# A change to a kernel

A Trainium2 kernel in Tile. Each change is traced through the code before it is run; then its result is given, and at the end why.

## The inputs

The reference program's inputs, by name, type and shape:

~~~text
L0_attn_x: float32 [8, 256, 128]
L0_attn_in_w: float32 [256, 128]
L0_attn_in_b: float32 [256]
L0_attn_conv_w: float32 [256, 1, 4]
L0_attn_conv_b: float32 [256]
L0_attn_xp_w: float32 [32, 256]
L0_attn_xp_b: float32 [32]
L0_attn_out_w: float32 [128, 16]
L0_attn_out_b: float32 [128]
L0_ffn_w1_w: float32 [512, 128]
L0_ffn_w1_s: float32 [512]
L0_ffn_w2_w: float32 [512, 128]
L0_ffn_w2_s: float32 [512]
L0_ffn_h1_w: float32 [512, 512]
L0_ffn_h1_s: float32 [512]
L0_ffn_h2_w: float32 [512, 512]
L0_ffn_h2_s: float32 [512]
L0_ffn_w3_w: float32 [128, 512]
L0_ffn_w3_s: float32 [128]
L1_attn_wq: float32 [128, 1024]
L1_attn_wk: float32 [128, 1024]
L1_attn_wv: float32 [128, 1024]
L1_attn_wo: float32 [1024, 128]
L1_attn_W1: float32 [16, 64, 64]
L1_attn_b1: float32 [16, 1, 64]
L1_attn_theta: float32 [16, 64, 1]
L1_attn_theta_bias: float32 [16, 1, 1]
L1_attn_alpha: float32 [64]
L1_attn_gamma: float32 [16, 1, 64]
L1_attn_beta: float32 [16, 1, 64]
L1_ffn_gate_w: float32 [8, 128]
L1_ffn_gate_b: float32 [8]
L1_ffn_w1: float32 [8, 128, 512]
L1_ffn_b1: float32 [8, 512]
L1_ffn_w2: float32 [8, 512, 128]
L1_ffn_b2: float32 [8, 128]
L1_ffn_sw1: float32 [128, 512]
L1_ffn_sb1: float32 [512]
L1_ffn_sw2: float32 [512, 128]
L1_ffn_sb2: float32 [128]
~~~

## The kernel

This version passes the check below.

~~~python
from contextlib import ExitStack
import numpy as np
import concourse.bacc as bacc
import concourse.bass as bass
import concourse.tile as tile
from concourse import mybir
from concourse._compat import with_exitstack
from concourse.bass_utils import run_bass_kernel_spmd
from concourse.masks import make_identity
F32 = mybir.dt.float32
AF = mybir.ActivationFunctionType
ALU = mybir.AluOpType
AX = mybir.AxisListType
P = 128
B, S, D = 8, 256, 128
NS = 16
DI = 256
FF = 512
H, HD, K = 16, 64, 64
HH = H // 2
NCH = S // K
NBP = B // 2
HC = H * HD
E = 8
NE = E + 1
TB = NBP * P
NT = NCH * NBP
NJ = 2 * B * S // P + E - 1
GJ = 3
NG = NJ // GJ
CAP = B * S
NXG = E * CAP + (NJ - 2 * B * S // P) * P
SLOTS = (0, 2, 3, 5, 1, 4)
EARLY, ROUTE = 8, 5
FFN = ((0, 8), (1, 8), (2, 8), (3, 8), (4, 2))
SHARED = ((5, 2), (13, 2), (14, 4), (15, 4), (16, 4))
ROUTED = ((6, 6), (7, 6), (8, 6), (9, 6), (10, 6), (11, 6), (12, 4))
FETCHES = ((13, 8), (14, 8), (15, 8), (16, 8))
C_EW2, C_EB1, C_EB2 = FF, 2 * FF, 2 * FF + 4
NEW = C_EB2 + D
I32 = mybir.dt.int32
C_INB, C_CW, C_CB = 0, 2, 10
C_W1S, C_W2S, C_H1S, C_H2S = 12, 16, 20, 24
C_ALPHA, C_INVK = 28, 29
NCOL = C_INVK + 1
R_XPB, R_OUTB, R_GB = 0, 32, 160
NRA = 184
R_B1, R_BE = 0, HC
R_G, R_TH = 0, HC
@with_exitstack
def tile_two_layers(ctx: ExitStack, tc: tile.TileContext, t: dict, out: bass.AP):
    nc = tc.nc
    const = ctx.enter_context(tc.tile_pool(name="const", bufs=1))
    small = ctx.enter_context(tc.tile_pool(name="small", bufs=2))
    ps1 = ctx.enter_context(tc.tile_pool(name="ps1", bufs=4, space=bass.MemoryType.PSUM))
    ps2 = ctx.enter_context(tc.tile_pool(name="ps2", bufs=2, space=bass.MemoryType.PSUM))
    side = {}
    side_ctx = ExitStack()
    side["ffn"] = side_ctx.enter_context(tc.tile_pool(name="ffn", bufs=1, side="right"))
    def bank(name):
        return ps1.tile([P, 512], F32, tag="bank", name=name)
    def two_banks(name):
        return ps2.tile([P, 2, 512], F32, tag="two", name=name)
    def resident(name, shape):
        return const.tile(shape, F32, tag=name, name=name)
    def resident_i(name, shape):
        return const.tile(shape, I32, tag=name, name=name)
    def load(name, shape, pool=const):
        sb = pool.tile(shape, F32, tag=name, name=name)
        nc.sync.dma_start(out=sb, in_=t[name])
        return sb
    ident = resident("ident", [P, P])
    make_identity(nc, ident)
    neg_half = resident("neg_half", [P, H])
    nc.gpsimd.memset(neg_half, -0.5)
    block_ones = resident("block_ones", [P, P])
    nc.gpsimd.memset(block_ones, 0.0)
    nc.gpsimd.memset(block_ones[0:64, 0:64], 1.0)
    nc.gpsimd.memset(block_ones[64:128, 64:128], 1.0)
    earlier = resident("earlier", [P, P])
    nc.gpsimd.memset(earlier, 1.0)
    nc.gpsimd.affine_select(
        out=earlier, in_=earlier, compare_op=ALU.is_gt, fill=0.0, base=0, pattern=[[1, P]],
        channel_multiplier=-1,
    )
    all_ones = resident("all_ones", [P, P])
    nc.gpsimd.memset(all_ones, 1.0)
    restart = resident("restart", [P, E, NBP])
    nc.gpsimd.memset(restart, 1.0)
    nc.gpsimd.memset(restart[:, :, 0:1], 0.0)
    rank = resident("rank", [P, E])
    room = resident("room", [P, E])
    free = resident("free", [P, E])
    for e in range(E):
        nc.gpsimd.memset(rank[:, e : e + 1], float(E - e))
        nc.gpsimd.memset(room[:, e : e + 1], float(e * CAP))
        nc.gpsimd.memset(free[:, e : e + 1], float(e * CAP))
    x1 = [resident(f"x1_{n}", [P, NBP, D]) for n in range(NCH)]
    xnT = [resident(f"xnT_{n}", [P, NBP, P]) for n in range(NCH)]
    xg_dram = tc.dram_tile([NXG, D], F32, name="xg_dram")
    yg_dram = tc.dram_tile([NJ * P, D], F32, name="yg_dram")
    turn = []
    def transfer(**what):
        ins = nc.gpsimd.indirect_dma_start(**what).ins
        tc.add_manual_dep(
            ins, turn[0].name,
            mybir.DependencyInfo(mybir.DependencyClass.NoSync, mybir.DependencyReason.DATA),
            reason="in turn",
        )
        return ins
    def rsqrt(dst, src, scale, eps, width):
        v = small.tile([P, H], F32, tag="rs_v", name="rs_v")
        nc.gpsimd.tensor_scalar(v[:, :width], src, scale, eps, ALU.mult, ALU.add)
        turn[:] = [nc.gpsimd.tensor_tensor(dst, v[:, :width], neg_half[:, :width], ALU.pow).ins]
    pending = []
    def later(f):
        pending.append(f)
    def flush():
        now, pending[:] = pending[:], []
        for f in now:
            f()
    def flush_all():
        while pending:
            flush()
    def ln_stats(src):
        st = small.tile([P, NBP, 6], F32, tag="ln_st", name="ln_st")
        mv = small.tile([P, NBP, 2], F32, tag="ln_mv", name="ln_mv")
        for i in range(NBP):
            nc.vector.bn_stats(st[:, i, :], src[:, i, :])
            nc.vector.bn_aggr(mv[:, i, :], st[:, i, :])
        rstd = small.tile([P, NBP], F32, tag="ln_r", name="ln_r")
        rsqrt(rstd, mv[:, :, 1], 1.0, 1e-5, NBP)
        return mv, rstd
    def ln_apply_T(src, stats, xn, dstT):
        mv, rstd = stats
        pt = bank("ln_pt").rearrange("p (i q) -> p i q", i=NBP)
        for i in range(NBP):
            nc.vector.tensor_scalar(
                xn[:, i, :], src[:, i, :], mv[:, i, 0:1], rstd[:, i : i + 1], ALU.subtract, ALU.mult
            )
            nc.tensor.transpose(pt[:, i, :], xn[:, i, :], ident)
        nc.scalar.copy(dstT, pt)
    ffn = side["ffn"]
    nc.sync.dma_start(out=x1[0], in_=t["x"][0])
    cols = load("cols", [P, NCOL])
    w1 = load("w1", [P, FF], ffn)
    w2 = load("w2", [P, FF], ffn)
    rows_a = resident("rows_a", [P, NRA])
    nc.sync.dma_start(out=rows_a, in_=t["rows_a"].partition_broadcast(P))
    slot = resident_i("slot", [P, NT, 2])
    slot_f = resident("slot_f", [P, NT, 2])
    wgt = resident("wgt", [P, NT, 2])
    eta = resident("eta", [P, NCH, NBP, H])
    te = resident("te", [P, 1])
    kc = resident("kc", [P, D])
    gw = resident("gw", [P, E + H])
    ready = []
    def scatter(tt, k, rows):
        ins = transfer(
            out=xg_dram,
            out_offset=bass.IndirectOffsetOnAxis(ap=slot[:, tt, k : k + 1], axis=0),
            in_=rows,
            in_offset=None,
        )
        tc.declare_no_dep(ins, group="scatter", reason="distinct rows")
        tc.add_to_no_dep_group("scatter", ins)
    def ffn_steps(n):
        s = {}
        def first(m):
            if m == 0:
                s["g"] = ffn.tile([P, 4, TB], F32, tag="g", name="g", bufs=2)
            ms = slice(m * P, (m + 1) * P)
            p1 = bank("p1")
            nc.tensor.matmul(p1, lhsT=w1[:, ms], rhs=xnT[n], start=True, stop=True)
            p2 = bank("p2")
            nc.tensor.matmul(p2, lhsT=w2[:, ms], rhs=xnT[n], start=True, stop=True)
            gs = ffn.tile([P, TB], F32, tag="gs", name="gs", bufs=2)
            nc.scalar.activation(gs, p1, AF.Silu, scale=cols[:, C_W1S + m : C_W1S + m + 1])
            later(
                lambda: nc.vector.scalar_tensor_tensor(
                    s["g"][:, m, :], p2, cols[:, C_W2S + m : C_W2S + m + 1], gs, ALU.mult, ALU.mult
                )
            )
        def hidden(w, c, src, dst, m):
            if m == 0:
                s[dst] = ffn.tile([P, 4, TB], F32, tag="g", name=dst, bufs=2)
            pm = bank("pm")
            for k in range(4):
                nc.tensor.matmul(
                    pm, lhsT=w[:, k, m * P : (m + 1) * P], rhs=s[src][:, k, :],
                    start=(k == 0), stop=(k == 3),
                )
            nc.scalar.activation(s[dst][:, m, :], pm, AF.Gelu, scale=cols[:, c + m : c + m + 1])
        def mix(half):
            if half == 0:
                s["po"] = bank("po0")
                nc.tensor.matmul(
                    s["po"], lhsT=ysp[:, n].rearrange("p x k -> p (x k)"),
                    rhs=out_w.rearrange("p b d -> p (b d)"), start=True, stop=False,
                )
            for bp in (2 * half, 2 * half + 1):
                for k in range(4):
                    nc.tensor.matmul(
                        s["po"][:, bp * D : (bp + 1) * D], lhsT=s["g2"][:, k, bp * P : (bp + 1) * P],
                        rhs=w3[:, k, :], start=False, stop=(bp == NBP - 1 and k == 3),
                    )
            if half == 1:
                later(residual)
        def residual():
            nc.vector.tensor_tensor(
                x1[n], x1[n], s["po"].rearrange("p (b d) -> p b d", b=NBP), ALU.add
            )
            s["stats"] = ln_stats(x1[n])
            later(norm)
        def norm():
            s["xn"] = const.tile([P, NBP, D], F32, tag="xn1", name="xn1")
            ln_apply_T(x1[n], s["stats"], s["xn"], xnT[n])
            nc.gpsimd.tensor_tensor(x1[n], x1[n], kc[:, None, :].to_broadcast([P, NBP, D]), ALU.add)
            later(gates)
        def gates():
            s["pg"] = bank("pg")[:, : NBP * (E + H)].rearrange("p (b c) -> p b c", b=NBP)
            for bp in range(NBP):
                nc.tensor.matmul(s["pg"][:, bp, :], lhsT=xnT[n][:, bp, :], rhs=gw, start=True, stop=True)
            later(scores)
        def scores():
            sg = small.tile([P, NBP, E + H], F32, tag="sg", name="sg")
            nc.vector.tensor_tensor(
                sg, s["pg"], rows_a[:, None, R_GB : R_GB + E + H].to_broadcast([P, NBP, E + H]), ALU.add
            )
            nc.scalar.activation(sg, sg, AF.Sigmoid)
            later(lambda: rates(sg))
        def rates(sg):
            nc.vector.tensor_scalar(eta[:, n], sg[:, :, E : E + H], te, None, ALU.mult)
            s["s"] = sg[:, :, 0:E]
            work = ffn.tile([P, 7, NBP * E], F32, tag="rt", name="rt")
            s["w"] = [work[:, i, :] for i in range(7)]
            choose(0)
            later(lambda: choose(1))
        def t_e(ap):
            return ap.rearrange("p (t e) -> p t e", e=E)
        def e_t(ap):
            return ap.rearrange("p (e t) -> p e t", e=E)
        mine = slice(n * NBP, (n + 1) * NBP)
        def choose(k):
            shape = [P, NBP, E]
            left = t_e(s["w"][2]) if k else s["s"]
            m = wgt[:, mine, k]
            nc.vector.tensor_reduce(m, left, AX.X, ALU.max)
            eq = t_e(s["w"][k])
            nc.vector.tensor_tensor(eq, left, m.unsqueeze(2).to_broadcast(shape), ALU.is_equal)
            nc.vector.tensor_tensor(eq, eq, rank[:, None, :].to_broadcast(shape), ALU.mult)
            mr = small.tile([P, NBP], F32, tag="tk_mr", name="tk_mr")
            nc.vector.tensor_reduce(mr, eq, AX.X, ALU.max)
            nc.vector.tensor_tensor(eq, eq, mr.unsqueeze(2).to_broadcast(shape), ALU.is_equal)
            if k == 0:
                nc.vector.scalar_tensor_tensor(t_e(s["w"][2]), eq, -4.0, s["s"], ALU.mult, ALU.add)
            else:
                sel = s["w"][3]
                nc.vector.tensor_tensor(sel, s["w"][0], s["w"][1], ALU.add)
                s["pn"] = bank("pn")[:, : 2 * NBP * E].rearrange("p (a c) -> p a c", a=2)
                nc.tensor.matmul(s["pn"][:, 0, :], lhsT=all_ones, rhs=sel, start=True, stop=True)
                nc.tensor.matmul(s["pn"][:, 1, :], lhsT=earlier, rhs=sel, start=True, stop=True)
                later(find_slots)
        def find_slots():
            cnt, upto = e_t(s["w"][4]), e_t(s["w"][5])
            nc.vector.tensor_copy(cnt, t_e(s["pn"][:, 0, :]).rearrange("p t e -> p e t"))
            nc.vector.tensor_tensor_scan(
                s["w"][5], restart.rearrange("p e t -> p (e t)"), s["w"][4], 0.0, ALU.mult, ALU.add
            )
            nc.vector.tensor_tensor(cnt, upto, cnt, ALU.subtract)
            nc.vector.tensor_tensor(cnt, cnt, free.unsqueeze(2).to_broadcast([P, E, NBP]), ALU.add)
            nc.vector.tensor_tensor(free, free, upto[:, :, NBP - 1], ALU.add)
            at = t_e(s["w"][6])
            nc.vector.tensor_tensor(at, cnt.rearrange("p e t -> p t e"), t_e(s["pn"][:, 1, :]), ALU.add)
            for k in range(2):
                best = t_e(s["w"][k])
                nc.vector.tensor_tensor(best, best, at, ALU.mult)
                nc.vector.tensor_reduce(slot_f[:, mine, k], best, AX.X, ALU.add)
            nc.vector.tensor_copy(slot[:, mine, :], slot_f[:, mine, :])
            for bp in range(NBP):
                for k in range(2):
                    ready.append(lambda bp=bp, k=k: scatter(n * NBP + bp, k, s["xn"][:, bp, :]))
        return (
            [lambda m=m: first(m) for m in range(4)]
            + [lambda m=m: hidden(h1w, C_H1S, "g", "g1", m) for m in range(4)]
            + [lambda m=m: hidden(h2w, C_H2S, "g1", "g2", m) for m in range(4)]
            + [lambda half=half: mix(half) for half in range(2)]
        )
    with tc.tile_pool(name="l0", bufs=1) as l0, tc.tile_pool(name="l0b", bufs=2) as l0b:
        for n in range(1, NCH):
            nc.sync.dma_start(out=x1[n], in_=t["x"][n])
        in_w = load("in_w", [P, DI], l0)
        h1w = load("h1", [P, 4, FF], ffn)
        xp_w = l0.tile([P, 2, 2 * NS + 1], F32, tag="xp_w", name="xp_w")
        nc.gpsimd.memset(xp_w[:, :, 2 * NS : 2 * NS + 1], 1.0)
        nc.sync.dma_start(out=xp_w[:, :, 0 : 2 * NS], in_=t["xp_w"])
        h2w = load("h2", [P, 4, FF], ffn)
        nc.sync.dma_start(out=gw[:, 0:E], in_=t["gate_w"])
        wk = load("wk", [P, HC])
        rows_g = l0.tile([P, 2 * HC], F32, tag="rows_g", name="rows_g")
        nc.sync.dma_start(out=rows_g, in_=t["rows_g"].partition_broadcast(P))
        w3 = load("w3", [P, 4, D], ffn)
        w3s = l0.tile([P, D], F32, tag="w3s", name="w3s")
        nc.sync.dma_start(out=w3s, in_=t["w3s"].partition_broadcast(P))
        out_w = ffn.tile([P, NBP, D], F32, tag="out_w", name="out_w")
        nc.gpsimd.memset(out_w, 0.0)
        for par in range(2):
            for bp in range(NBP):
                r = par * 64 + bp * NS
                nc.sync.dma_start(out=out_w[r : r + NS, bp, :], in_=t["out_w"])
        wv = load("wv", [P, HC])
        rows_b = resident("rows_b", [P, 2 * HC])
        nc.sync.dma_start(out=rows_b, in_=t["rows_b"].partition_broadcast(P))
        W0 = load("W1", [P, HH, HD])
        wo = load("wo", [P, HH, D])
        wqT = load("wqT", [P, HH, D], l0)
        headT = load("headT", [P, 2, HH], l0)
        shared_w = resident("shared_w", [P, NEW])
        nc.sync.dma_start(out=shared_w, in_=t["moe_w"][E * P : NE * P, :])
        wq = load("wq", [P, HC])
        zeros = l0.tile([P, D], F32, tag="zeros", name="zeros")
        nc.gpsimd.memset(zeros, 0.0)
        nc.sync.dma_start(
            out=xg_dram.rearrange("(j p) d -> p j d", p=P),
            in_=zeros[:, None, :].to_broadcast([P, NXG // P, D]),
        )
        def layernorm0(n):
            xn = l0b.tile([P, NBP, D], F32, tag="ln_xn", name="ln_xn")
            ln_apply_T(x1[n], ln_stats(x1[n]), xn, xnT[n])
            nc.gpsimd.tensor_tensor(
                x1[n], x1[n], rows_a[:, None, R_OUTB : R_OUTB + D].to_broadcast([P, NBP, D]), ALU.add
            )
        layernorm0(0)
        steps = ffn_steps(0)
        for step in steps[:4]:
            step()
            flush()
        for n in range(1, NCH):
            layernorm0(n)
        hs = []
        for half in range(2):
            hp = l0b.tile([P, B, S + 3], F32, tag="hp", name="hp")
            nc.gpsimd.memset(hp[:, :, 0:3], 0.0)
            for n in range(NCH):
                ph = bank("ph")
                nc.tensor.matmul(
                    ph, lhsT=in_w[:, half * P : (half + 1) * P], rhs=xnT[n], start=True, stop=True
                )
                nc.scalar.activation(
                    hp[:, :, 3 + n * K : 3 + (n + 1) * K],
                    ph.rearrange("p (b k) -> p b k", b=B),
                    AF.Identity,
                    bias=cols[:, C_INB + half : C_INB + half + 1],
                )
            hc = l0.tile([P, B, S], F32, tag=f"hc_{half}", name=f"hc_{half}")
            cw = C_CW + 4 * half
            nc.vector.tensor_scalar(
                hc, hp[:, :, 3 : 3 + S], cols[:, cw + 3 : cw + 4],
                cols[:, C_CB + half : C_CB + half + 1], ALU.mult, ALU.add,
            )
            for j in range(3):
                nc.vector.scalar_tensor_tensor(
                    hc, hp[:, :, j : j + S], cols[:, cw + j : cw + j + 1], hc, ALU.mult, ALU.add
                )
            nc.scalar.activation(hc, hc, AF.Silu)
            hs.append(hc)
        nc.vector.tensor_tensor(
            w3, w3, w3s[:, None, :].to_broadcast([P, 4, D]), ALU.mult
        )
        for step in steps[4:12]:
            step()
        pab = bank("pab").rearrange("p (a j q) -> p a j q", a=2, j=2)
        abT = l0.tile([P, 2, 2, P], F32, tag="abT", name="abT")
        for j in range(2):
            pxp = bank("pxp")[:, : B * (2 * NS + 1)].rearrange("p (b c) -> p b c", b=B)
            for b in range(B):
                for half in range(2):
                    nc.tensor.matmul(
                        pxp[:, b, :], lhsT=hs[half][:, b, j * P : (j + 1) * P], rhs=xp_w[:, half, :],
                        start=(half == 0), stop=(half == 1),
                    )
            xp = l0b.tile([P, B, 2 * NS], F32, tag="xp", name="xp")
            nc.vector.tensor_tensor(
                xp, pxp[:, :, 0 : 2 * NS],
                rows_a[:, None, R_XPB : R_XPB + 2 * NS].to_broadcast([P, B, 2 * NS]), ALU.add,
            )
            ab = l0b.tile([P, 2, 2, NBP, NS], F32, tag="ab", name="ab")
            by_parity = "p (bp par) s -> p par bp s"
            ea = l0b.tile([P, B, NS], F32, tag="ea", name="ea")
            nc.scalar.activation(ea, xp[:, :, 0:NS], AF.Exp)
            nc.scalar.activation(ab[:, 0], ea.rearrange(by_parity, par=2), AF.Exp, scale=-1.0)
            nc.scalar.activation(ea, xp[:, :, NS : 2 * NS], AF.Silu)
            nc.vector.tensor_tensor(
                ea, ea, pxp[:, :, 2 * NS : 2 * NS + 1].to_broadcast([P, B, NS]), ALU.mult
            )
            nc.vector.tensor_copy(ab[:, 1], ea.rearrange(by_parity, par=2))
            for a in range(2):
                nc.tensor.transpose(pab[:, a, j, :], ab[:, a].rearrange("p x y s -> p (x y s)"), ident)
        nc.scalar.copy(abT, pab)
        ys = l0.tile([P, S], F32, tag="ys", name="ys")
        nc.vector.tensor_tensor_scan(
            ys, abT[:, 0].rearrange("p j q -> p (j q)"), abT[:, 1].rearrange("p j q -> p (j q)"),
            0.0, ALU.mult, ALU.add,
        )
        ysp = ffn.tile([P, NCH, 2, K], F32, tag="ysp", name="ysp")
        nc.gpsimd.memset(ysp, 0.0)
        for par in range(2):
            r = slice(par * 64, par * 64 + 64)
            nc.vector.tensor_copy(ysp[r, :, par, :], ys[r, :].rearrange("p (n k) -> p n k", n=NCH))
        th = rows_g[:, R_TH : R_TH + HC]
        nc.vector.tensor_tensor(th, th, wk, ALU.mult)
        nc.vector.tensor_reduce(
            gw[:, E : E + H], th.rearrange("p (h d) -> p h d", h=H), AX.X, ALU.add
        )
        nc.vector.tensor_scalar(
            te, cols[:, C_INVK : C_INVK + 1], cols[:, C_ALPHA : C_ALPHA + 1], 0.0, ALU.add, ALU.max
        )
        nc.vector.tensor_scalar(te, te, 1.0 / HD, None, ALU.mult)
        gam = rows_g[:, R_G : R_G + HC].rearrange("p (h d) -> p h d", h=H)
        beta = rows_b[:, R_BE : R_BE + HC].rearrange("p (h d) -> p h d", h=H)
        gam2 = resident("gam2", [P, H, HD])
        nc.gpsimd.tensor_tensor(wv, wv, wk, ALU.subtract)
        nc.gpsimd.tensor_tensor(wv, wv, rows_g[:, R_G : R_G + HC], ALU.mult)
        nc.gpsimd.tensor_tensor(gam2, gam, gam, ALU.mult)
        nc.gpsimd.tensor_tensor(beta, beta, gam, ALU.mult)
        B0 = rows_b[:, R_B1 : R_B1 + HC].rearrange("p (h d) -> p h d", h=H)
        for src, groups in ((W0, HH), (B0, H)):
            m = small.tile([P, H], F32, tag="cmean", name="cmean")[:, :groups]
            nc.vector.tensor_reduce(m, src, AX.X, ALU.add)
            nc.vector.tensor_scalar(m, m, 1.0 / HD, None, ALU.mult)
            nc.vector.tensor_tensor(
                src, src, m.unsqueeze(2).to_broadcast([P, groups, HD]), ALU.subtract
            )
        pf = bank("pf")
        for hp in range(HH):
            nc.tensor.matmul(
                pf[:, 0:D], lhsT=wqT[:, hp, :], rhs=wo[:, hp, :], start=(hp == 0), stop=(hp == HH - 1)
            )
        wqo = resident("wqo", [P, D])
        nc.scalar.copy(wqo, pf[:, 0:D])
        bpad = l0.tile([P, HH, P], F32, tag="bpad", name="bpad")
        nc.gpsimd.tensor_copy(bpad, headT[:, 1, :].unsqueeze(2).to_broadcast([P, HH, P]))
        pf2 = bank("pf2")[:, 0:D]
        for hp in range(HH):
            nc.tensor.matmul(
                pf2, lhsT=bpad[:, hp, :], rhs=wo[:, hp, :], start=(hp == 0), stop=(hp == HH - 1)
            )
        nc.vector.scalar_tensor_tensor(kc, shared_w[:, C_EB2:NEW], 0.1, pf2, ALU.mult, ALU.add)
        nc.vector.tensor_tensor(
            wo, wo, headT[:, 0, :].unsqueeze(2).to_broadcast([P, HH, D]), ALU.mult
        )
        for step in steps[12:]:
            step()
        ffn1 = ffn_steps(1)
        flush()
        for step in ffn1[:EARLY]:
            step()
            flush()
        flush_all()
    l1 = ctx.enter_context(tc.tile_pool(name="l1", bufs=1, reuse_waits="tile"))
    l1b = ctx.enter_context(tc.tile_pool(name="l1b", bufs=2, reuse_waits="tile"))
    def open_moe():
        side_ctx.close()
        side["moe"] = ctx.enter_context(tc.tile_pool(name="moe", bufs=2, side="right", reuse_waits="tile"))
    wrow = resident_i("wrow", [P, NJ])
    xrow = resident_i("xrow", [P, NJ])
    yslot = resident_i("yslot", [P, NT, 2])
    def routing_steps():
        r = {}
        def work(name):
            return side["moe"].tile([P, NEW], F32, tag="ew", name=name, bufs=4)
        def constants():
            open_moe()
            r["w"], r["v"] = work("rt_w"), work("rt_v")
            w = r["w"]
            ints = w[:, 0:NJ].bitcast(I32)
            nc.gpsimd.iota(ints, [[1, NJ]], base=0, channel_multiplier=0)
            r["count"] = w[:, NJ : 2 * NJ]
            nc.gpsimd.tensor_copy(r["count"], ints)
            r["count128"] = w[:, 2 * NJ : 2 * NJ + NT]
            nc.gpsimd.tensor_scalar(r["count128"], r["count"][:, 0:NT], float(P), None, ALU.mult)
            r["tiles"] = w[:, 100 : 100 + E]
            r["last"] = w[:, 110 : 110 + E]
            r["row"] = w[:, 120 : 120 + NJ]
            r["first"] = w[:, 160 : 160 + NJ]
            r["past"] = w[:, 200 : 200 + NJ * E].rearrange("p (j e) -> p j e", e=E)
            r["full"] = w[:, 520 : 520 + E * NT].rearrange("p (e t) -> p e t", e=E)
        def tiles():
            n_tiles, last, past = r["tiles"], r["last"], r["past"]
            nc.vector.tensor_tensor(last, free, room, ALU.subtract)
            nc.vector.tensor_tensor(
                r["full"], last.unsqueeze(2).to_broadcast([P, E, NT]),
                r["count128"][:, None, :].to_broadcast([P, E, NT]), ALU.is_gt,
            )
            nc.vector.tensor_reduce(n_tiles, r["full"], AX.X, ALU.add)
            nc.vector.tensor_tensor_scan(last, all_ones[:, 0:E], n_tiles, 0.0, ALU.mult, ALU.add)
            nc.vector.tensor_tensor(
                past, last[:, None, :].to_broadcast([P, NJ, E]),
                r["count"][:, :, None].to_broadcast([P, NJ, E]), ALU.is_le,
            )
            row = r["row"]
            nc.vector.tensor_reduce(row, past, AX.X, ALU.add)
            nc.vector.tensor_scalar(row, row, float(P), None, ALU.mult)
            nc.vector.tensor_copy(wrow, row)
        def rows():
            past, first, row = r["past"], r["first"], r["row"]
            nc.vector.tensor_tensor(
                past, past, r["tiles"][:, None, :].to_broadcast([P, NJ, E]), ALU.mult
            )
            nc.vector.tensor_reduce(first, past, AX.X, ALU.add)
            nc.vector.tensor_tensor(first, r["count"], first, ALU.subtract)
            nc.vector.tensor_scalar(first, first, float(P), None, ALU.mult)
            nc.vector.scalar_tensor_tensor(first, row, float(CAP // P), first, ALU.mult, ALU.add)
            nc.vector.tensor_copy(xrow, first)
        def results():
            step = r["last"][:, 0 : E - 1]
            nc.vector.tensor_scalar(step, r["tiles"][:, 0 : E - 1], float(P), -float(CAP), ALU.mult, ALU.add)
            shape = [P, NT * 2, E - 1]
            over = r["v"][:, 0 : NT * 2 * (E - 1)].rearrange("p (c e) -> p c e", e=E - 1)
            flat = slot_f.rearrange("p t k -> p (t k)")
            nc.vector.tensor_tensor(
                over, flat.unsqueeze(2).to_broadcast(shape),
                room[:, None, 1:E].to_broadcast(shape), ALU.is_ge,
            )
            nc.vector.tensor_tensor(over, over, step[:, None, :].to_broadcast(shape), ALU.mult)
            sums = r["v"][:, 1000 : 1000 + NT * 2]
            nc.vector.tensor_reduce(sums, over, AX.X, ALU.add)
            nc.vector.tensor_tensor(sums, flat, sums, ALU.add)
            nc.vector.tensor_copy(yslot.rearrange("p t k -> p (t k)"), sums)
        def weights():
            tot = small.tile([P, NT], F32, tag="tk_tot", name="tk_tot")
            nc.vector.tensor_tensor(tot, wgt[:, :, 0], wgt[:, :, 1], ALU.add)
            nc.vector.tensor_scalar(tot, tot, 1e-6, None, ALU.add)
            nc.vector.reciprocal(tot, tot)
            nc.vector.tensor_tensor(wgt, wgt, tot.unsqueeze(2).to_broadcast([P, NT, 2]), ALU.mult)
        return [constants, tiles, rows, results, weights]
    def shared_steps(n, half):
        held = {}
        pairs = slice(2 * half, 2 * half + 2)
        def first():
            held["hid"] = side["moe"].tile([P, 4, 2 * P], F32, tag="hid", name="hid", bufs=1)
            for i in range(2):
                pm = bank("pm1").rearrange("p (m q) -> p m q", m=2)
                for j in range(2):
                    m = 2 * i + j
                    nc.tensor.matmul(
                        pm[:, j, :], lhsT=shared_w[:, m * P : (m + 1) * P], rhs=xnT[n][:, pairs, :],
                        start=True, stop=True,
                    )
                for j in range(2):
                    m = 2 * i + j
                    nc.scalar.activation(
                        held["hid"][:, m, :], pm[:, j, :], AF.Gelu,
                        bias=shared_w[:, C_EB1 + m : C_EB1 + m + 1],
                    )
        def second():
            py = bank("py")[:, : 2 * D]
            for i in range(2):
                for m in range(4):
                    nc.tensor.matmul(
                        py[:, i * D : (i + 1) * D], lhsT=held["hid"][:, m, i * P : (i + 1) * P],
                        rhs=shared_w[:, C_EW2 + m * D : C_EW2 + (m + 1) * D],
                        start=(m == 0), stop=(m == 3),
                    )
            x = x1[n][:, pairs, :]
            nc.vector.scalar_tensor_tensor(
                x, py.rearrange("p (b d) -> p b d", b=2), 0.1, x, ALU.mult, ALU.add
            )
        return [first, second]
    ew, xg, xgT, hidden, ysum, unsummed = {}, {}, {}, {}, {}, []
    def expert_weights(j):
        if j < NJ:
            w = side["moe"].tile([P, NEW], F32, tag="ew", name=f"ew_{j}", bufs=4)
            r = nc.sync.value_load(wrow[0:1, j : j + 1], min_val=0, max_val=E * P)
            nc.sync.dma_start(out=w, in_=t["moe_w"][bass.ds(r, P), :])
            ew[j] = w
    def routed_tokens(g):
        if g < NG:
            xg[g] = side["moe"].tile([P, GJ, D], F32, tag="xg", name="xg")
            for i in range(GJ):
                j = g * GJ + i
                r = nc.sync.value_load(xrow[0:1, j : j + 1], min_val=0, max_val=NXG - P)
                nc.sync.dma_start(out=xg[g][:, i, :], in_=xg_dram[bass.ds(r, P), :])
    def routed_tokens_T(g):
        if g < NG:
            pt = bank("pxg")[:, : GJ * P].rearrange("p (j q) -> p j q", j=GJ)
            src = xg.pop(g)
            for j in range(GJ):
                nc.tensor.transpose(pt[:, j, :], src[:, j, :], ident)
            xgT[g] = side["moe"].tile([P, GJ, P], F32, tag="xgT", name="xgT")
            nc.vector.tensor_copy(xgT[g], pt)
    def routed_first(j):
        w = ew[j]
        ph = bank("phd")
        hid = side["moe"].tile([P, 4, P], F32, tag="rhid", name="rhid")
        for m in range(4):
            ms = slice(m * P, (m + 1) * P)
            nc.tensor.matmul(
                ph[:, ms], lhsT=w[:, ms], rhs=xgT[j // GJ][:, j % GJ, :], start=True, stop=True
            )
        for m in range(4):
            ms = slice(m * P, (m + 1) * P)
            nc.scalar.activation(
                hid[:, m, :], ph[:, ms], AF.Gelu, bias=w[:, C_EB1 + m : C_EB1 + m + 1]
            )
        hidden[j] = hid
    def routed_second(j):
        w = ew[j]
        hid = hidden.pop(j)
        py = bank("pyr")[:, :D]
        for m in range(4):
            nc.tensor.matmul(
                py, lhsT=hid[:, m, :], rhs=w[:, C_EW2 + m * D : C_EW2 + (m + 1) * D],
                start=(m == 0), stop=(m == 3),
            )
        unsummed.append((j, py))
    def routed_sums():
        for j, py in unsummed:
            g, i = divmod(j, GJ)
            if i == 0:
                ysum[g] = side["moe"].tile([P, GJ, D], F32, tag="ys", name="ys")
            nc.vector.tensor_tensor(ysum[g][:, i, :], py, ew.pop(j)[:, C_EB2:NEW], ALU.add)
            if i == GJ - 1:
                nc.sync.dma_start(
                    out=yg_dram[g * GJ * P : (g + 1) * GJ * P, :].rearrange("(j p) d -> p j d", p=P),
                    in_=ysum.pop(g),
                )
        unsummed.clear()
    def routed_step(j):
        if j == 0:
            expert_weights(0)
            expert_weights(1)
            expert_weights(2)
            routed_tokens(0)
            routed_tokens_T(0)
            routed_first(0)
        routed_sums()
        expert_weights(j + 3)
        if j % GJ == 0:
            routed_tokens(j // GJ + 1)
        if j % GJ == 1:
            routed_tokens_T(j // GJ + 1)
        if j + 1 < NJ:
            routed_first(j + 1)
        if j < NJ:
            routed_second(j)
    fetched = []
    def fetch(tt, k):
        y = side["moe"].tile([P, D], F32, tag="yc", name="yc", bufs=6)
        transfer(
            out=y, out_offset=None, in_=yg_dram,
            in_offset=bass.IndirectOffsetOnAxis(ap=yslot[:, tt, k : k + 1], axis=0),
        )
        fetched.append((tt, k, y))
    def add_fetched(keep):
        while len(fetched) > keep:
            tt, k, y = fetched.pop(0)
            n, bp = divmod(tt, NBP)
            nc.vector.scalar_tensor_tensor(
                x1[n][:, bp, :], y, wgt[:, tt, k : k + 1], x1[n][:, bp, :], ALU.mult, ALU.add
            )
    Wst = [l1.tile([P, 2, HH, HD], F32, tag=f"W_{bp}", name=f"W_{bp}") for bp in range(NBP)]
    Bst = [l1.tile([P, H, HD], F32, tag=f"B_{bp}", name=f"B_{bp}") for bp in range(NBP)]
    def heads(ap):
        return ap.rearrange("p (h d) -> p h d", h=H)
    def full(ap):
        return ap.rearrange("p a b -> p (a b)")
    def project(xT, w, name):
        pp = two_banks(name)
        for j in range(2):
            nc.tensor.matmul(pp[:, j, :], lhsT=xT, rhs=w[:, j * 512 : (j + 1) * 512], start=True, stop=True)
        return heads(full(pp))
    def transpose_pairs(src, name, bufs=2):
        pt = full(two_banks(f"p{name}")).rearrange("p (h q) -> p h q", h=HH)
        for hp in range(HH):
            nc.tensor.transpose(
                pt[:, hp, :], src[:, 2 * hp : 2 * hp + 2, :].rearrange("p a c -> p (a c)"), ident
            )
        dst = l1b.tile([P, HH, P], F32, tag=name, name=name, bufs=bufs)
        nc.scalar.copy(dst, pt)
        return dst
    queries = {}
    def query_pairs(c, h0):
        if c not in queries:
            queries[c] = l1b.tile([P, HH, 2 * P], F32, tag="xqT", name="xqT")
        n, half = divmod(c, 2)
        pq = full(two_banks("pq")).rearrange("p (h q) -> p h q", q=2 * P)
        for i in range(HH // 2):
            nc.tensor.matmul(
                pq[:, i, :], lhsT=wq[:, (h0 + i) * P : (h0 + i + 1) * P],
                rhs=xnT[n][:, 2 * half : 2 * half + 2, :], start=True, stop=True,
            )
        nc.scalar.copy(queries[c][:, h0 : h0 + HH // 2, :], pq)
    def apply_W(xT, t0, W, name):
        pz = two_banks(name)
        z4 = pz.rearrange("p a (h d) -> p a h d", h=HH)
        for hp in range(HH):
            for b in range(2):
                for a in range(2):
                    ra, rb = slice(a * 64, a * 64 + 64), slice(b * 64, b * 64 + 64)
                    nc.tensor.matmul(
                        z4[rb, a, hp, :], lhsT=xT[ra, hp, t0 + b * 64 : t0 + b * 64 + 64],
                        rhs=W[ra, hp, :] if W is W0 else W[ra, b, hp, :], start=True, stop=True,
                    )
        return z4
    def add_bias(dst, z4, bias):
        by_pair = "p (h a) d -> p h a d"
        nc.vector.tensor_tensor(
            dst.rearrange(by_pair, a=2), z4.rearrange("p a h d -> p h a d"),
            bias.rearrange(by_pair, a=2), ALU.add,
        )
    def per_head(ap):
        return ap.unsqueeze(2).to_broadcast([P, H, HD])
    def square(z):
        sq = l1b.tile([P, H, HD], F32, tag="scr", name="sq")
        nc.scalar.activation(sq, z, AF.Square)
        return sq
    def inverse_std(sq):
        v = small.tile([P, H], F32, tag="var", name="var")
        nc.vector.tensor_reduce(v, sq, AX.X, ALU.add)
        r = small.tile([P, H], F32, tag="rstd", name="rstd")
        rsqrt(r, v, 1.0 / HD, 1e-6, H)
        return r
    class Unit:
        def __init__(self, u):
            self.u = u
            self.n, self.bp = divmod(u, NBP)
        def old(self):
            return (W0, B0) if self.n == 0 else (Wst[self.bp], Bst[self.bp])
        def keys(self):
            self.xk = l1b.tile([P, H, HD], F32, tag="xk", name="xk", bufs=3)
            nc.scalar.copy(self.xk, project(xnT[self.n][:, self.bp, :], wk, "pk"))
        def keys_T(self):
            self.xkT = transpose_pairs(self.xk, "xkT", bufs=1)
        def queries(self):
            query_pairs(self.u // 2, HH // 2 * (self.u % 2))
        def target(self):
            self.t = l1b.tile([P, H, HD], F32, tag="u", name="u", bufs=1)
            nc.vector.tensor_tensor(
                self.t, beta, project(xnT[self.n][:, self.bp, :], wv, "pv"), ALU.subtract
            )
        def apply_keys(self):
            self.z4 = apply_W(self.xkT, 0, self.old()[0], "pz")
        def states(self):
            self.xh = l1b.tile([P, H, HD], F32, tag="xh", name="xh")
            add_bias(self.xh, self.z4, self.old()[1])
            self.sq = square(self.xh)
        def states_std(self):
            self.r = inverse_std(self.sq)
        def normalise(self):
            nc.vector.tensor_tensor(self.xh, self.xh, per_head(self.r), ALU.mult)
            self.er = small.tile([P, H], F32, tag="er", name="er")
            nc.vector.tensor_tensor(self.er, self.r, eta[:, self.n, self.bp, :], ALU.mult)
            self.g = l1b.tile([P, H, HD], F32, tag="gx", name="gx")
            nc.gpsimd.tensor_tensor(self.g, self.xh, gam2, ALU.mult)
            turn[:] = [nc.gpsimd.tensor_tensor(self.g, self.g, self.t, ALU.add).ins]
        def means(self):
            self.s1 = small.tile([P, H], F32, tag="s1", name="s1")
            nc.vector.tensor_reduce(self.s1, self.g, AX.X, ALU.add)
            scr = l1b.tile([P, H, HD], F32, tag="scr", name="scr")
            nc.vector.tensor_tensor(scr, self.g, self.xh, ALU.mult)
            self.s2 = small.tile([P, H], F32, tag="s2", name="s2")
            nc.vector.tensor_reduce(self.s2, scr, AX.X, ALU.add)
            nc.vector.tensor_scalar(self.s1, self.s1, 1.0 / HD, None, ALU.mult)
            nc.vector.tensor_scalar(self.s2, self.s2, 1.0 / HD, None, ALU.mult)
        def gradient(self):
            nc.vector.tensor_tensor(self.xh, self.xh, per_head(self.s2), ALU.mult)
            nc.vector.tensor_tensor(self.g, self.g, self.xh, ALU.subtract)
            nc.vector.tensor_tensor(self.g, self.g, per_head(self.s1), ALU.subtract)
            nc.vector.tensor_tensor(self.g, self.g, per_head(self.er), ALU.mult)
        def steps_of_W(self):
            g = self.g
            self.pw = two_banks("pw")
            w4 = self.pw.rearrange("p b (h d) -> p b h d", h=HH)
            for hp in range(HH):
                for a in range(2):
                    for b in range(2):
                        ra, rb = slice(a * 64, a * 64 + 64), slice(b * 64, b * 64 + 64)
                        nc.tensor.matmul(
                            w4[ra, b, hp, :], lhsT=self.xk[rb, 2 * hp + a, :], rhs=g[rb, 2 * hp + a, :],
                            start=True, stop=True,
                        )
            self.w4 = w4
            self.pb = two_banks("pb")
            for j in range(2):
                nc.tensor.matmul(
                    self.pb[:, j, :], lhsT=block_ones, rhs=full(g[:, j * HH : (j + 1) * HH, :]),
                    start=True, stop=True,
                )
        def update(self):
            W, b = self.old()
            if self.n == 0:
                W = W0[:, None].to_broadcast([P, 2, HH, HD])
            nc.vector.tensor_tensor(Wst[self.bp], W, self.w4, ALU.subtract)
            nc.vector.tensor_tensor(Bst[self.bp], b, heads(full(self.pb)), ALU.subtract)
        def apply_queries(self):
            self.z4 = apply_W(queries[self.u // 2], self.u % 2 * P, Wst[self.bp], "pzq")
        def outputs(self):
            self.o = l1b.tile([P, H, HD], F32, tag="o", name="o", bufs=1)
            add_bias(self.o, self.z4, Bst[self.bp])
            self.sq = square(self.o)
        def outputs_std(self):
            self.r = inverse_std(self.sq)
        def normalise_outputs(self):
            nc.vector.tensor_tensor(self.o, self.o, per_head(self.r), ALU.mult)
        def outputs_T(self):
            self.oT = transpose_pairs(self.o, "oT", bufs=1)
        def mix_heads(self):
            self.po = bank("po1")[:, :D]
            for hp in range(HH):
                nc.tensor.matmul(
                    self.po, lhsT=self.oT[:, hp, :], rhs=wo[:, hp, :], start=(hp == 0), stop=False
                )
            nc.tensor.matmul(
                self.po, lhsT=xnT[self.n][:, self.bp, :], rhs=wqo, start=False, stop=True
            )
        def residual(self):
            x = x1[self.n][:, self.bp, :]
            nc.vector.tensor_tensor(x, x, self.po, ALU.add)
    units = NCH * NBP
    fill = {u: [] for u in range(units + 2)}
    moves = {u: [] for u in range(units + 2)}
    steps = ffn1[EARLY:] + ffn_steps(2) + ffn_steps(3)
    for turn_u, k in FFN:
        fill[turn_u] += [steps.pop(0) for _ in range(k)]
    route = routing_steps()
    fill[ROUTE] += [route.pop(0)]
    shared = [step for n in range(NCH) for half in range(2) for step in shared_steps(n, half)]
    for turn_u, k in SHARED:
        fill[turn_u] += [shared.pop(0) for _ in range(k)]
    fill[ROUTE] += route
    routed = [lambda j=j: routed_step(j) for j in range(NJ + 1)]
    for turn_u, k in ROUTED:
        fill[turn_u] += [routed.pop(0) for _ in range(k)]
    fetches = [lambda tt=tt, k=k: fetch(tt, k) for tt in range(NT) for k in range(2)]
    for turn_u, k in FETCHES:
        moves[turn_u] += [fetches.pop(0) for _ in range(k)]
    ctx.enter_context(tc.manual_schedule(engines={mybir.EngineType.DVE}))
    live = {0: Unit(0)}
    live[0].keys()
    live[0].keys_T()
    live[0].queries()
    live[0].apply_keys()
    for u in range(units + 2):
        new = Unit(u + 1) if u + 1 < units else None
        if new:
            live[u + 1] = new
        z, g, o = live.get(u), live.get(u - 1), live.pop(u - 2, None)
        todo = fill[u]
        ready += moves[u]
        def transfers(k):
            add_fetched(3)
            for _ in range(min(k, len(ready))):
                ready.pop(0)()
        slots = [0] * len(SLOTS)
        for k in range(len(todo)):
            slots[SLOTS[k % len(SLOTS)]] += 1
        def filler():
            flush()
            for _ in range(slots.pop(0)):
                flush()
                todo.pop(0)()
        if z:
            z.states()
        if new:
            new.keys()
        if g:
            g.means()
        filler()
        if new:
            new.keys_T()
        if z:
            z.states_std()
        transfers(3)
        if z:
            z.target()
        if o:
            o.normalise_outputs()
        filler()
        if new:
            new.queries()
        if o:
            o.outputs_T()
        if g:
            g.gradient()
        filler()
        if o:
            o.mix_heads()
        if z:
            z.normalise()
        transfers(3)
        if g:
            g.steps_of_W()
        if o:
            o.residual()
        filler()
        if g:
            g.update()
            g.apply_queries()
        filler()
        if new:
            new.apply_keys()
        if g:
            g.outputs()
        filler()
        if g:
            g.outputs_std()
        transfers(2)
    while ready:
        transfers(3)
    add_fetched(0)
    for n in range(NCH):
        nc.sync.dma_start(out=out[n], in_=x1[n])
def _f(a):
    return np.ascontiguousarray(np.asarray(a))
def _by_tile(x):
    return _f(x.reshape(NBP, 2, NCH, K, D).transpose(2, 1, 3, 0, 4).reshape(NCH, P, NBP, D))
def _chunks(v):
    return v.reshape(-1, P).T
def _layouts(i):
    i = {k: np.asarray(v) for k, v in i.items()}
    a, f, q, m = "L0_attn_", "L0_ffn_", "L1_attn_", "L1_ffn_"
    conv_w = i[a + "conv_w"].reshape(2, P, 4).transpose(1, 0, 2).reshape(P, 8)
    inv_k = (np.float32(1) / np.arange(1, K + 1, dtype=np.float32)).astype(np.float32)
    cols = np.concatenate(
        [
            _chunks(i[a + "in_b"]), conv_w, _chunks(i[a + "conv_b"]),
            _chunks(i[f + "w1_s"]), _chunks(i[f + "w2_s"]), _chunks(i[f + "h1_s"]), _chunks(i[f + "h2_s"]),
            np.tile(i[q + "alpha"], 2)[:, None], np.tile(inv_k, 2)[:, None],
        ],
        axis=1,
    )
    rows_a = np.concatenate(
        [i[a + "xp_b"], i[a + "out_b"], i[m + "gate_b"], i[q + "theta_bias"].reshape(-1)]
    )
    rows_b = np.concatenate([i[q + k].reshape(-1) for k in ("b1", "beta")])
    rows_g = np.concatenate([i[q + k].reshape(-1) for k in ("gamma", "theta")])
    def k_major(w):
        return w.reshape(-1, P, w.shape[-1]).transpose(1, 0, 2)
    w1 = np.concatenate([i[m + "w1"], i[m + "sw1"][None]])
    w2 = np.concatenate([i[m + "w2"], i[m + "sw2"][None]])
    b1 = np.concatenate([i[m + "b1"], i[m + "sb1"][None]])
    b2 = np.concatenate([i[m + "b2"], i[m + "sb2"][None]])
    moe_w = np.concatenate(
        [
            w1, w2.reshape(NE, 4, P, D).transpose(0, 2, 1, 3).reshape(NE, P, FF),
            b1.reshape(NE, 4, P).transpose(0, 2, 1), np.broadcast_to(b2[:, None, :], (NE, P, D)),
        ],
        axis=2,
    ).reshape(NE * P, NEW)
    laid = {
        "x": _by_tile(i[a + "x"]),
        "in_w": i[a + "in_w"].T,
        "cols": cols,
        "rows_a": rows_a,
        "w3s": i[f + "w3_s"],
        "rows_b": rows_b,
        "rows_g": rows_g,
        "xp_w": k_major(i[a + "xp_w"].T),
        "out_w": i[a + "out_w"].T,
        "w1": i[f + "w1_w"].T,
        "w2": i[f + "w2_w"].T,
        "h1": k_major(i[f + "h1_w"].T),
        "h2": k_major(i[f + "h2_w"].T),
        "w3": k_major(i[f + "w3_w"].T),
        "wq": i[q + "wq"],
        "wk": i[q + "wk"],
        "wv": i[q + "wv"],
        "wo": i[q + "wo"].reshape(HH, P, D).transpose(1, 0, 2),
        "wqT": k_major(i[q + "wq"].T),
        "headT": np.stack([i[q + k].reshape(HH, P).T for k in ("gamma", "beta")], axis=1),
        "W1": i[q + "W1"].reshape(HH, P, HD).transpose(1, 0, 2),
        "gate_w": i[m + "gate_w"].T,
        "moe_w": moe_w,
    }
    return {k: _f(v) for k, v in laid.items()}
def kernel(**inputs):
    arrays = _layouts(inputs)
    nc = bacc.Bacc("TRN2", target_bir_lowering=False, num_devices=1)
    t = {
        k: nc.dram_tensor(f"in_{k}", v.shape, mybir.dt.from_np(v.dtype), kind="ExternalInput").ap()
        for k, v in arrays.items()
    }
    out = nc.dram_tensor("out", (NCH, P, NBP, D), F32, kind="ExternalOutput").ap()
    with tile.TileContext(nc) as tc:
        tile_two_layers(tc, t, out)
    r = run_bass_kernel_spmd(nc, [{f"in_{k}": v for k, v in arrays.items()}], core_ids=[0])
    y = r.results[0]["out"]
    return _f(y.reshape(NCH, 2, K, NBP, D).transpose(3, 1, 0, 2, 4).reshape(B, S, D))
~~~

## The check

Each version is built for the chip and then run in the instruction-level simulator with its race detector on. The run must end, and the outputs must be finite and agree with the reference within bounds. A version can fail by a data race, a semaphore race, a deadlock, NaN or inf, wrong values, a read of memory that it has not written, or a refusal by the build. The simulator fills memory that was never written with NaN and refuses most reads of bytes that still belong to an earlier tile. Tile gives a tile its slot at its first write; tiles of one tag take their slots in the order in which the code first writes them, while other ready work may be reordered; a deadlock over slots is found when the kernel is built. The race detector takes semaphore waits and drains, with what follows from them, as order. Queue order serves between TensorE's matmuls and transposes, except in the row-tile case below; on another engine it does not order a compute instruction's write after an earlier compute instruction's read, whatever the distance. It also counts as data races, when nothing orders them, two engines on one PSUM bank and 32-partition quadrant, reads included; two matmuls from different row tiles of one tiling mode into one bank and quadrant; and two Pool instructions in which different Q7 cores both read or both write the same 16 partitions, the cores being counted from each operand's start partition. A wait on an engine's compute instruction covers its earlier compute instructions. Most reads of SBUF or PSUM bytes last written under another tensor's name are refused, padding included.

## Change 1, to the kernel above

~~~diff
--- before.py
+++ after.py
@@ -512,6 +512,7 @@
             nc.vector.tensor_scalar(first, first, float(P), None, ALU.mult)
             nc.vector.scalar_tensor_tensor(first, row, float(CAP // P), first, ALU.mult, ALU.add)
             nc.vector.tensor_copy(xrow, first)
+            load_first_tiles()
         def results():
             step = r["last"][:, 0 : E - 1]
             nc.vector.tensor_scalar(step, r["tiles"][:, 0 : E - 1], float(P), -float(CAP), ALU.mult, ALU.add)
@@ -567,7 +568,7 @@
                 x, py.rearrange("p (b d) -> p b d", b=2), 0.1, x, ALU.mult, ALU.add
             )
         return [first, second]
-    ew, xg, xgT, hidden, ysum, unsummed = {}, {}, {}, {}, {}, []
+    ew, xg, xgT, hidden, ysum, unsummed, unstored = {}, {}, {}, {}, {}, [], []
     def expert_weights(j):
         if j < NJ:
             w = side["moe"].tile([P, NEW], F32, tag="ew", name=f"ew_{j}", bufs=4)
@@ -576,7 +577,7 @@
             ew[j] = w
     def routed_tokens(g):
         if g < NG:
-            xg[g] = side["moe"].tile([P, GJ, D], F32, tag="xg", name="xg")
+            xg[g] = side["moe"].tile([P, GJ, D], F32, tag="xg", name="xg", bufs=3)
             for i in range(GJ):
                 j = g * GJ + i
                 r = nc.sync.value_load(xrow[0:1, j : j + 1], min_val=0, max_val=NXG - P)
@@ -621,29 +622,37 @@
                 ysum[g] = side["moe"].tile([P, GJ, D], F32, tag="ys", name="ys")
             nc.vector.tensor_tensor(ysum[g][:, i, :], py, ew.pop(j)[:, C_EB2:NEW], ALU.add)
             if i == GJ - 1:
-                nc.sync.dma_start(
-                    out=yg_dram[g * GJ * P : (g + 1) * GJ * P, :].rearrange("(j p) d -> p j d", p=P),
-                    in_=ysum.pop(g),
-                )
+                unstored.append(g)
         unsummed.clear()
+    def store_results():
+        while unstored:
+            g = unstored.pop()
+            nc.sync.dma_start(
+                out=yg_dram[g * GJ * P : (g + 1) * GJ * P, :].rearrange("(j p) d -> p j d", p=P),
+                in_=ysum.pop(g),
+            )
+    def load_first_tiles():
+        routed_tokens(0)
+        for j in range(3):
+            expert_weights(j)
+        routed_tokens(1)
     def routed_step(j):
         if j == 0:
-            expert_weights(0)
-            expert_weights(1)
-            expert_weights(2)
-            routed_tokens(0)
             routed_tokens_T(0)
             routed_first(0)
+        if j % GJ == 0:
+            routed_tokens(j // GJ + 2)
+        store_results()
         routed_sums()
         expert_weights(j + 3)
-        if j % GJ == 0:
-            routed_tokens(j // GJ + 1)
         if j % GJ == 1:
             routed_tokens_T(j // GJ + 1)
         if j + 1 < NJ:
             routed_first(j + 1)
         if j < NJ:
             routed_second(j)
+        if j == NJ:
+            store_results()
     fetched = []
     def fetch(tt, k):
         y = side["moe"].tile([P, D], F32, tag="yc", name="yc", bufs=6)
~~~

### Trace

1. The hunks, in order.
 - `rows()` ends with `load_first_tiles()`. This brings SP register loads, DMAs and tiles of tags `xg` and `ew` into turn 5.
 - A list `unstored` is added.
 - Tag `xg` goes from the pool's 2 buffers to 3.
 - `routed_sums` appends `g` to `unstored`; the store to `yg_dram` moves into `store_results`.
 - `load_first_tiles` traces `routed_tokens(0)`, `expert_weights(0..2)` and `routed_tokens(1)`.
 - `routed_step` loses those loads at `j == 0`, fetches `j // GJ + 2` instead of `+ 1`, stores before it sums, and stores once more at `j == NJ`.

2. Names and closures. `load_first_tiles` is a local function called by `rows`, which runs only inside the main loop, after every definition. `ew` and `xg` are then bound, and `side["moe"]` is set by `constants`, which is popped before `rows`. The seven targets of the dictionary line match seven values: five dictionaries and two lists. No name is missing.

3. Registers. `expert_weights` reads `wrow[0:1, j : j + 1]`, written in `tiles()` by `nc.vector.tensor_copy(wrow, row)`. `routed_tokens` reads `xrow`, written on the line just before the new call. Both writers precede their readers in the trace, so Tile orders them with semaphores. The bounds `E * P` and `NXG - P` are unchanged.

4. Tag `xg`. The tile is `GJ * D * 4` = 3·128·4 = 1536 bytes a partition, so the growth is one such slot.
 - Groups 0 and 1 are written in turn 5.
 - Step 0 transposes group 0 and then loads group 2 into the third slot.
 - Step 1 transposes group 1. Step 3 loads group 3 into group 0's slot, whose readers were traced at step 0.
 - Step 36 asks for group 14, and `if g < NG` with NG = 13 stops it.
 Every load has a slot whose last reader was traced earlier.

5. Stores. Group 0 gets its sums at steps 1, 2 and 3 (j = 0, 1, 2), so `unstored` is `[0]` after step 3 and is stored at the top of step 4, before `ysum[1]` is first written there. The last group, 12, is completed by j = 38 at step 39. There `store_results()` runs before the sums and finds nothing, and `if j == NJ` with NJ = 39 then stores it. Fetches begin at turn 13; `ROUTED` ends at turn 12. All of `yg_dram` is therefore stored before the first fetch is traced.

6. Tag `ew`, four buffers. Its members are not only the expert weights. `work` also uses it: `return side["moe"].tile([P, NEW], F32, tag="ew", name=name, bufs=4)`, and `constants` makes `r["w"], r["v"] = work("rt_w"), work("rt_v")`. A tile takes its slot at its first write, so the order of first writes decides.
 - `rt_w`: first written in `constants`, by the `iota` into `w[:, 0:NJ]`.
 - `rt_v`: named only in `results()`, as `over = r["v"][...]` and `sums = r["v"][...]`. Its first write is the `tensor_tensor` with `ALU.is_ge` into `over`.
 The order of the steps is set by `fill[ROUTE]`: `constants`, two shared steps, then `tiles`, `rows`, `results`, `weights`. The fillers pop from the front, so `rows` precedes `results`.

7. The order before the change: `rt_w`, `rt_v`, `ew_0`, `ew_1` fill the four slots. `ew_2` follows at turn 6 and takes a slot given back by `rt_w` or `rt_v`, whose last readers in `results` are already traced. That terminates.

8. The order after the change: `rt_w` takes slot 0 in `constants`. At the end of `rows`, `ew_0`, `ew_1` and `ew_2` take slots 1, 2 and 3. `results` then writes `rt_v`, the fifth tile. Could some slot be free by then?
 - Slot 0: is `rt_w` finished? `results` writes `step`, a slice of `r["last"]` in `rt_w`, and then runs `nc.vector.tensor_tensor(over, over, step[:, None, :].to_broadcast(shape), ALU.mult)`. This reads `rt_w` and also reads `over`. It comes after `rt_v`'s first write and depends on its data. So `rt_w` cannot be released before `rt_v` has been written, and `rt_v` cannot be written before a slot is released.
 - Slots 1 to 3: `ew_0` is read last by `ew.pop(j)[:, C_EB2:NEW]` in `routed_sums` at step 1, a VectorE add in turn 6. `ew_1` and `ew_2` have their last reads later still. VectorE is under `manual_schedule(engines={mybir.EngineType.DVE})`, so its instructions keep the code's order, and that add comes behind the blocked `is_ge`.

9. Could the scheduler let `rt_v` go before the weights? Tiles of one tag are first written in the order the code writes them, so `rt_v` stays fifth behind `ew_2`. The weight DMAs wait on `wrow` and a free slot; slots 1 to 3 are free for them. Nothing escapes the cycle: the `is_ge` write waits for a release, and all four releases lie behind that write.

10. A second place: the contents read early. `routed_tokens(0)` and `(1)` now read `xg_dram` in turn 5's fourth filler. The last chunk's `find_slots` is flushed in the second filler of that turn, and only one `transfers(3)` lies between, so at least five of its eight scatters are traced after the read. Tile follows traced order, so any of those rows falling in the first six tiles would be read before being written. Whether they fall there depends on the routing values, so wrong values are possible. They would show only in a run that gets that far.

11. Weighing. The `xg` growth, the moved stores and the register reads close. The early read of `xg_dram` is a possible value fault. The cycle on tag `ew` does not depend on data or timing: five tiles must be alive at once in four slots, and VectorE's fixed order shuts off the other releases. It should be met first, when the kernel is built, as a deadlock over slots.

Verdict before the run: it deadlocks (chance of passing: 3 in 100).

### Result

The version deadlocked.

~~~text
DeadlockException: Deadlock detected!
Tile pk_2434 (needed by I-2435, InstMatmult from kernel.py::680) is waiting for a slot of tag 'two' of pool 'ps2' (bufs=2); all of that tag's slots are held by pz_2375, pzq_2336.
Tile rt_v_2072 (needed by I-2370, InstTensorTensor from kernel.py::522) is waiting for a slot of tag 'ew' of pool 'moe' (bufs=4); all of that tag's slots are held by ew_0_2270, ew_1_2281, ew_2_2292, rt_w_2071.
If the tiles on a line above must be live at the same time, raise bufs= for their tag or give some of them another tag.
  line 994, in kernel: with tile.TileContext(nc) as tc:
~~~

## Trying a fix

Step 8 found it: ew_0, ew_1, ew_2 and rt_w hold tag 'ew', so rt_v_2072 cannot start at I-2370. The call must follow `results()`'s last use of rt_v. Step 10's early reads, group 2's at step 0 included, also need every scatter traced first.

~~~diff
--- before.py
+++ after.py
@@ -513,5 +513,4 @@
             nc.vector.scalar_tensor_tensor(first, row, float(CAP // P), first, ALU.mult, ALU.add)
             nc.vector.tensor_copy(xrow, first)
-            load_first_tiles()
         def results():
             step = r["last"][:, 0 : E - 1]
@@ -529,4 +528,5 @@
             nc.vector.tensor_tensor(sums, flat, sums, ALU.add)
             nc.vector.tensor_copy(yslot.rearrange("p t k -> p (t k)"), sums)
+            load_first_tiles()
         def weights():
             tot = small.tile([P, NT], F32, tag="tk_tot", name="tk_tot")
@@ -633,4 +633,6 @@
             )
     def load_first_tiles():
+        while ready:
+            ready.pop(0)()
         routed_tokens(0)
         for j in range(3):
~~~

`rt_w` and `rt_v` now start before the weights, and all their readers are traced before `ew_2` asks for a slot, so it gets one without a cycle. The five scatters left are traced before any load from `xg_dram`, after `slot` and their `turn` instruction. Five transfers in a row on Pool are a new load, and a fault hidden behind the deadlock is possible, but the third `xg` buffer and the later stores appear to close. Chance of passing: 85 in 100.

The patched version passed the check.

The run confirms that the call at the end of `results()` cures the cycle; the patched version was not run on a chip. No run tested the drain of `ready` alone, and the kernel before the change passed with three scatters traced after its first read. "must follow `results()`'s last use of rt_v" is too strong: to avoid the cycle it is enough that rt_v's first write comes before ew_2's. The patch traces the loads one filler later than the change did, still in turn 5 and before `routed_step(0)`, and it gives up the spacing of five scatters.

## Why change 1 failed

The deciding rule, first writes of one tag in code order, is the check's. A fifth tile of tag `ew` therefore needs a slot whose last reader neither depends on its own first write nor stands behind it in VectorE's fixed order.

Before the change the loads came in `routed_step(0)`, after `results()`, so both scratch tiles were first written before any expert weight and had their last readers already traced.

On a chip. The build stops while the instructions are being ordered, so no program exists and nothing reaches a chip.

The trace in hindsight. The verdict was right, and step 8 decided it; the run bears out its holders.

Step 10's doubt was not run, since the build stopped first. Its count holds: five of eight scatters are traced after the early read. The patched version traces all of them before any load from `xg_dram`, through the loop over `ready`. The kernel before the change traced three scatters after its first read and still passed, so the tracing order alone did not settle whether the check would see wrong values.

To carry over. When loads into a shared tag are moved earlier, list that tag's tiles by first write rather than by `tile()` call, scratch tiles included. Then check that each tile beyond `bufs` finds a slot whose last reader does not depend on its own first write, or queue behind it on an engine whose order is fixed.
